# A change to a kernel

A Trainium2 kernel in Tile. Each change is traced through the code before it is run; then its result is given, and at the end why.

## The inputs

From the reference program:

~~~python
kernel_name = 'mk_xattn_seq_d4_seqx_r4_5dce55'
~~~

The reference program's inputs, by name, type and shape:

~~~text
x: float32 [2, 1024, 288]
ctx_1152: float32 [2, 154, 288]
mask_BxSxS2_ff0: float32 [2, 1024, 154]
L0_xattn_ln1_g: float32 [288]
L0_xattn_ln1_b: float32 [288]
L0_xattn_wq1: float32 [288, 288]
L0_xattn_bq1: float32 [288]
L0_xattn_wk1: float32 [288, 288]
L0_xattn_bk1: float32 [288]
L0_xattn_wv1: float32 [288, 288]
L0_xattn_bv1: float32 [288]
L0_xattn_wo1: float32 [288, 288]
L0_xattn_bo1: float32 [288]
L0_xattn_ln2_g: float32 [288]
L0_xattn_ln2_b: float32 [288]
L0_xattn_wq2: float32 [288, 288]
L0_xattn_bq2: float32 [288]
L0_xattn_wk2: float32 [288, 288]
L0_xattn_bk2: float32 [288]
L0_xattn_wv2: float32 [288, 288]
L0_xattn_bv2: float32 [288]
L0_xattn_wo2: float32 [288, 288]
L0_xattn_bo2: float32 [288]
L0_xattn_ln3_g: float32 [288]
L0_xattn_ln3_b: float32 [288]
L0_xattn_wfc1: float32 [1152, 288]
L0_xattn_bfc1: float32 [1152]
L0_xattn_wfc2: float32 [288, 1152]
L0_xattn_bfc2: float32 [288]
L1_xattn_ln1_g: float32 [288]
L1_xattn_ln1_b: float32 [288]
L1_xattn_wq1: float32 [288, 288]
L1_xattn_bq1: float32 [288]
L1_xattn_wk1: float32 [288, 288]
L1_xattn_bk1: float32 [288]
L1_xattn_wv1: float32 [288, 288]
L1_xattn_bv1: float32 [288]
L1_xattn_wo1: float32 [288, 288]
L1_xattn_bo1: float32 [288]
L1_xattn_ln2_g: float32 [288]
L1_xattn_ln2_b: float32 [288]
L1_xattn_wq2: float32 [288, 288]
L1_xattn_bq2: float32 [288]
L1_xattn_wk2: float32 [288, 288]
L1_xattn_bk2: float32 [288]
L1_xattn_wv2: float32 [288, 288]
L1_xattn_bv2: float32 [288]
L1_xattn_wo2: float32 [288, 288]
L1_xattn_bo2: float32 [288]
L1_xattn_ln3_g: float32 [288]
L1_xattn_ln3_b: float32 [288]
L1_xattn_wfc1: float32 [1152, 288]
L1_xattn_bfc1: float32 [1152]
L1_xattn_wfc2: float32 [288, 1152]
L1_xattn_bfc2: float32 [288]
L2_xattn_Wq: float32 [288, 288]
L2_xattn_Wk: float32 [288, 288]
L2_xattn_Wv: float32 [288, 288]
L2_xattn_Wo: float32 [288, 288]
L2_xattn_Wk_vip: float32 [288, 288]
L2_xattn_Wv_vip: float32 [288, 288]
L2_xattn_Wo_vip: float32 [288, 288]
L3_xattn_Wq: float32 [288, 288]
L3_xattn_Wk: float32 [288, 288]
L3_xattn_Wv: float32 [288, 288]
L3_xattn_Wo: float32 [288, 288]
L3_xattn_Wk_vip: float32 [288, 288]
L3_xattn_Wv_vip: float32 [288, 288]
L3_xattn_Wo_vip: float32 [288, 288]
~~~

## The kernel

This version passes the check below. Parts that the changes do not touch are left out, as marked.

~~~python
import math
from contextlib import ExitStack
import concourse.bass as bass
import concourse.tile as tile
from concourse import mybir
from concourse._compat import with_exitstack
from concourse.masks import make_identity
F32 = mybir.dt.float32
BF16 = mybir.dt.bfloat16
AF = mybir.ActivationFunctionType
ALU = mybir.AluOpType
AX = mybir.AxisListType
P = 128
B, S, C, T = 2, 1024, 288, 154
H, D = 16, 18
FF = 1152
NCH = B * S // P
HC = 4
HQ = HC * P
KC = 96
TK = 77
NVIP = 68
NTXT = T - NVIP
G = 4
VS = D + 1
VW = H * VS + 16
MAGIC = 12582912.0
SCALE = 1.0 / math.sqrt(D)
Q_PARTS = (2, 1, 0, 1, 0, 0)
K_PARTS = (0, 1, 2, 0, 1, 0)
KR = len(Q_PARTS) * D
KM = KR + 12
FT = (0, 108, 180)
FR = 6 * D
NZ = 12
CZ = C + NZ
KZ = CZ // 3
FZ = 1170
KF = FZ // 10
ATTEND = 3
@with_exitstack
def tile_xattn(ctx: ExitStack, tc: tile.TileContext, ins: dict, out: bass.AP):
    nc = tc.nc
    PSUM = bass.MemoryType.PSUM
    const = ctx.enter_context(tc.tile_pool(name="const", bufs=1))
    work = ctx.enter_context(tc.tile_pool(name="work", bufs=2))
    small = ctx.enter_context(tc.tile_pool(name="small", bufs=4))
    dram = ctx.enter_context(
        tc.tile_pool(name="dram", bufs=4, space=bass.MemoryType.DRAM)
    )
    ps_x = ctx.enter_context(tc.tile_pool(name="ps_x", bufs=3, space=PSUM))
    ps_s = ctx.enter_context(tc.tile_pool(name="ps_s", bufs=1, space=PSUM))
    ps_o = ctx.enter_context(tc.tile_pool(name="ps_o", bufs=1, space=PSUM))
    ps_m = ctx.enter_context(tc.tile_pool(name="ps_m", bufs=2, space=PSUM))
    ident = const.tile([P, P], F32, name="ident")
    make_identity(nc, ident)
    ident16 = const.tile([P, P], BF16, name="ident16")
    nc.vector.tensor_copy(ident16, ident)
    neghalf = const.tile([P, HC], F32, name="neghalf")
    nc.vector.memset(neghalf, -0.5)
    nmagic = const.tile([P, 1], F32, name="nmagic")
    nc.vector.memset(nmagic, -MAGIC)
    ones4 = const.tile([P, 4], F32, name="ones4")
    nc.vector.tensor_reduce(
        ones4, ident[:, KR:KM].rearrange("p (j k) -> p j k", k=3), AX.X, ALU.add
    )
    ones22 = ones4.rearrange("p (j r) -> p j r", r=2)
    def head_rows(kt, heads, nt):
        for q in range(heads // 4):
            nc.gpsimd.tensor_copy(
                kt[96:P, 4 * q : 4 * q + 4, :],
                ones4[96:P, :].unsqueeze(2).to_broadcast([P - 96, 4, nt]),
            )
    def pair_rows(kt):
        ktv = kt.rearrange("p (q j) t -> p q j t", j=2)
        for q in range(H // 2):
            for n, (k0, k1) in enumerate(((0, NTXT), (NTXT, T))):
                nc.gpsimd.tensor_copy(
                    ktv[96:P, q, :, k0:k1],
                    ones22[96:P, :, n : n + 1].to_broadcast([P - 96, 2, k1 - k0]),
                )
    x = const.tile([P, NCH, C], F32, name="x")
    xd = ins["x"].rearrange("b (n p) c -> p (b n) c", p=P)
    od = out.rearrange("b (n p) c -> p (b n) c", p=P)
    for n in range(NCH):
        nc.sync.dma_start(out=x[:, n, :], in_=xd[:, n, :])
    def heads(ap):
        return ap.rearrange("p (h d) -> p h d", d=D)
    def big(name):
        return work.tile([P, FF], F32, tag="big", name=name, bufs=3)
    def bf(name):
        return work.tile([P, 3 * HQ], BF16, tag="bf", name=name, bufs=3)
    def row512(name):
        return work.tile([P, HQ], F32, tag="row512", name=name, bufs=3)
    def mm(name, dtype=F32):
        n = 512 if dtype == F32 else 1024
        return ps_m.tile([P, n], dtype, tag="mm", name=name)
    def wide(name, dtype=F32):
        n = 1024 if dtype == F32 else 2048
        return ps_s.tile([P, n], dtype, tag="s", name=name)
    def view(ap, **kw):
        names = list(kw)
        return ap.rearrange(f"p ({' '.join(names)}) -> p {' '.join(names)}", **kw)
    ctxT = const.tile([KC, 3, B * T], F32, name="ctxT")
    cx = big("cx")
    cxv = view(cx[:TK], n=4, c=C)
    nc.gpsimd.dma_start(
        out=cxv, in_=ins["ctx_1152"].rearrange("b (n p) c -> p (b n) c", p=TK)
    )
    for n in range(4):
        pt = mm("ctx_t")
        ptv = view(pt[:KC, 0 : 3 * TK], k=3, t=TK)
        for k in range(3):
            nc.tensor.transpose(
                ptv[:, k, :], cxv[:, n, k * KC : (k + 1) * KC], ident[:TK, :TK]
            )
        nc.scalar.copy(ctxT[:, :, n * TK : (n + 1) * TK], ptv)
    def load_row(dst, name):
        nc.gpsimd.dma_start(out=dst, in_=ins[name].partition_broadcast(P))
    def load_ln(pre, n):
        t = wpool.tile([P, 2, C], F32, tag="ln", name=f"{pre}ln{n}", bufs=3)
        load_row(t[:, 0, :], f"{pre}ln{n}_g")
        load_row(t[:, 1, :], f"{pre}ln{n}_b")
        return t
    def load_f32(pool, name, bufs):
        t = pool.tile([KC, 3, C], F32, tag="c3", name=name, bufs=bufs)
        nc.gpsimd.dma_start(out=t, in_=ins[name].rearrange("(k p) o -> p k o", p=KC))
        return t
    def load_col(dst, b_name):
        for n, f in enumerate(FT):
            nc.sync.dma_start(
                out=dst[:, n : n + 1], in_=ins[b_name][f : f + FR].unsqueeze(1)
            )
    def three(eng, parts, r):
        for k, part in enumerate(parts):
            eng.tensor_copy(part, r)
            if k < 2:
                eng.tensor_tensor(r, r, part, ALU.subtract)
    def quantise_rows(w, bias, n, width, pad, name):
        rows = w.shape[0]
        wm = small.tile([rows, 10, 3], F32, tag="wstat", name=name, bufs=2)
        mx, mn, sw, rs, am, mg, u, zw, z, be = (wm[:, j, 0:n] for j in range(10))
        nc.vector.tensor_reduce(mx, w, AX.X, ALU.max)
        nc.vector.tensor_reduce(mn, w, AX.X, ALU.min)
        nc.vector.tensor_tensor(sw, mx, mn, ALU.subtract)
        nc.vector.tensor_scalar(sw, sw, 1.0 / 255.0, 1e-8, ALU.mult, ALU.add)
        nc.vector.reciprocal(rs, sw)
        nc.vector.scalar_tensor_tensor(am, mn, -1.0, mx, ALU.mult, ALU.max)
        nc.vector.tensor_tensor(am, am, rs, ALU.mult)
        nc.vector.tensor_scalar(mg, am, 4194304.0, MAGIC, ALU.is_lt, ALU.mult)
        nc.vector.tensor_tensor(u, mn, rs, ALU.mult)
        nc.vector.scalar_tensor_tensor(u, u, -1.0, mg, ALU.mult, ALU.add)
        nc.vector.tensor_tensor(u, u, mg, ALU.subtract)
        nc.vector.tensor_scalar(zw, u, 128.0, None, ALU.subtract)
        for j in range(n):
            c = slice(j, j + 1)
            nc.vector.tensor_scalar(
                w[:, j, :], w[:, j, :], rs[:, c], mg[:, c], ALU.mult, ALU.add
            )
            nc.vector.tensor_scalar(
                w[:, j, :], w[:, j, :], mg[:, c], zw[:, c], ALU.subtract, ALU.add
            )
        q = bf(f"{name}q")
        qv = view(q[:rows, 0 : n * (width + pad)], n=n, i=width + pad)
        nc.gpsimd.tensor_scalar(qv[:, :, 0:width], w, 127.0, -128.0, ALU.min, ALU.max)
        def col(k):
            return qv[:, :, width + k]
# ... lines 168 to 179 left out
    def new_row(name):
        return wpool.tile([P, C], F32, tag="row", name=name, bufs=8)
    def scale_row(row, cols, name):
        pb = mm(f"{name}p")
        for n, c in enumerate(cols):
            nc.tensor.matmul(
                pb[:, n * KC : (n + 1) * KC],
                lhsT=c.to_broadcast([KC, P]),
                rhs=ident[:KC, :KC],
                start=True,
                stop=True,
            )
        nc.scalar.copy(row, pb[:, 0:C])
    def transpose_weight(qv, rows, name):
        qw = wpool.tile([KZ, 3, 3, FR], BF16, tag="qw", name=f"{name}t", bufs=11)
        qw = qw[:, :, :, 0:rows]
        for k in range(3):
            pt = mm(f"{name}pt", BF16)
            ptv = view(pt[:KZ, 0 : 3 * rows], n=3, o=rows)
            for n in range(3):
                nc.tensor.transpose(
                    ptv[:, n, :], qv[:, n, k * KZ : (k + 1) * KZ], ident16[:rows, :rows]
                )
            nc.vector.tensor_copy(qw[:, k, :, :], ptv)
        return qw
    def bias_cols(b_name, spans, name):
        t = small.tile([FR, 3], F32, tag="bias", name=name, bufs=2)
        for n, (f0, f1) in enumerate(spans):
            nc.sync.dma_start(
                out=t[: f1 - f0, n : n + 1], in_=ins[b_name][f0:f1].unsqueeze(1)
            )
        return t
    def prep(w_name, b_name, row0=0):
        name = f"{w_name}_{row0}"
        row = new_row(f"{name}row")
        spans = [(row0 + n * KC, row0 + (n + 1) * KC) for n in range(3)]
        bias = bias_cols(b_name, spans, f"{name}b")[:KC]
        wv = view(big(f"{name}w")[:KC, 0 : 3 * C], n=3, i=C)
        nc.sync.dma_start(
            out=wv,
# ... lines 220 to 225 left out
    def prep_T(w_name, b_name, scaled=False):
        name = w_name
        col = wpool.tile([FR, 3], F32, tag="col", name=f"{name}col", bufs=5)
        bias = bias_cols(b_name, [(f, f + FR) for f in FT], f"{name}b")
        wv = view(big(f"{name}w")[:FR, 0 : 3 * C], n=3, i=C)
        for n, f in enumerate(FT):
            nc.sync.dma_start(out=wv[:, n, :], in_=ins[w_name][f : f + FR, :])
        qv, sw = quantise_rows(wv, bias, 3, C, NZ, f"{name}s")
        qw = transpose_weight(qv, FR, name)
        nc.vector.tensor_scalar(col, sw, SCALE if scaled else 1.0, None, ALU.mult)
        return qw, col
    def prep_fc2(pre):
        name = f"{pre}wfc2"
        row = new_row(f"{name}row")
        qw = wpool.tile([KF, 10, C], BF16, tag="fc2", name=f"{name}t")
        spans = [(n * KC, (n + 1) * KC) for n in range(3)]
        bias = bias_cols(f"{pre}bfc2", spans, f"{name}b")[:KC]
        cols = []
        for n in range(3):
# ... lines 245 to 258 left out
            c = wpool.tile([KC, 1], F32, tag="fc2col", name=f"{name}c{n}", bufs=3)
# ... lines 260 to 263 left out
    def quantise(h, q, s, n, width, name):
        st = small.tile([P, 4, HC], F32, tag="qstat", name=name)
        am, rs, qs, r = (st[:, j, 0:n] for j in range(4))
        nc.vector.tensor_reduce(am, h, AX.X, ALU.max, apply_absolute_value=True)
        nc.vector.tensor_scalar(s, am, 1.0 / 127.0, 1e-8, ALU.mult, ALU.add)
        nc.vector.reciprocal(rs, s)
        def cols(k0, k1):
            return q[:, :, width + k0 : width + k1]
        nc.gpsimd.tensor_copy(cols(9, 12), rs.unsqueeze(2).to_broadcast([P, n, 3]))
# ... lines 273 to 294 left out
    def ln_quantise(c0, ln, eps, s, name):
        st = small.tile([P, HC, 6], F32, tag="bn", name=f"{name}st")
        mv = small.tile([P, HC, 2], F32, tag="mv", name=f"{name}mv")
        rstd = small.tile([P, HC], F32, tag="rstd", name=f"{name}r")
# ... lines 299 to 305 left out
        shift = small.tile([P, HC], F32, tag="shift", name=f"{name}sh")
        nc.vector.scalar_tensor_tensor(
            shift.unsqueeze(2), mv[:, :, 0:1], -1.0, rstd.unsqueeze(2), ALU.mult, ALU.mult
        )
        h = view(big(f"{name}h"), c=HC, w=C)
        for c in range(HC):
            nc.scalar.activation(
# ... lines 313 to 317 left out
            )
        for j, op in ((0, ALU.mult), (1, ALU.add)):
            nc.gpsimd.tensor_tensor(
                h, h, ln[:, j : j + 1, :].to_broadcast([P, HC, C]), op
            )
        q = view(bf(f"{name}q")[:, 0 : HC * CZ], c=HC, w=CZ)
        quantise(h, q, s, HC, C, f"{name}qs")
        return q
    def transposed(q, name):
        qT = view(bf(f"{name}qT")[:KZ], k=3, t=HQ)
        for c0 in range(0, HC, 2):
            ptv = view(mm(f"{name}pt", BF16)[:KZ, 0 : 6 * P], k=3, t=2 * P)
            for c in range(2):
                for k in range(3):
                    nc.tensor.transpose(
                        ptv[:, k, c * P : (c + 1) * P],
                        q[:, c0 + c, k * KZ : (k + 1) * KZ],
# ... lines 335 to 338 left out
    def matmul3(ps, lhs, rhs):
        for k in range(3):
            nc.tensor.matmul(ps, lhsT=lhs(k), rhs=rhs(k), start=(k == 0), stop=(k == 2))
    def quant_linear(qT, c, w, s, dst, name, shape=lambda ap: ap):
        qw, row = w
        ps = mm(name)[:, 0:C]
        matmul3(
            ps,
            lambda k: qT[:, k, c * P : (c + 1) * P],
            lambda k: qw[:, k, :, :],
        )
        nc.vector.scalar_tensor_tensor(
            dst, shape(ps), s, shape(row), ALU.mult, ALU.mult
        )
    def add_to_x(n, t):
        nc.gpsimd.tensor_tensor(x[:, n, :], x[:, n, :], t, ALU.add)
    def tmp(name):
        return work.tile([P, C], F32, tag="tmp", name=name, bufs=3)
    def out_linear(a, c0, w, name):
        s = small.tile([P, HC], F32, tag="s", name=f"{name}s")
        q = view(bf(f"{name}q")[:, 0 : HC * CZ], c=HC, w=CZ)
        quantise(a, q, s, HC, C, f"{name}qs")
        qT = transposed(q, name)
        for c in range(HC):
            t = tmp(f"{name}t")
            quant_linear(qT, c, w, s[:, c : c + 1], t, f"{name}mm")
            add_to_x(c0 + c, t)
    def token_scales(s, name):
        pb = mm(f"{name}p")
        for c in range(HC):
            nc.tensor.matmul(
                pb[:FR, c * P : (c + 1) * P],
                lhsT=s[:, c : c + 1].to_broadcast([P, FR]),
                rhs=ident,
                start=True,
                stop=True,
            )
        sb = work.tile([FR, HQ], F32, tag="sb", name=name, bufs=1)
        nc.scalar.copy(sb, pb[:FR, :])
        return sb
    def split(y, bias, nt, name):
        st = work.tile([FR, 3, HQ], BF16, tag="parts", name=f"{name}st")[:, :, 0:nt]
        if bias is None:
            nc.scalar.copy(st[:, 0, :], y)
            nc.gpsimd.tensor_tensor(y, y, st[:, 0, :], ALU.subtract)
        else:
            nc.scalar.activation(st[:, 0, :], y, AF.Identity, bias=bias, scale=1.0)
            nc.vector.scalar_tensor_tensor(
                y, y, bias, st[:, 0, :], ALU.add, ALU.subtract
            )
        nc.scalar.copy(st[:, 1, :], y)
        nc.gpsimd.tensor_tensor(st[:, 2, :], y, st[:, 1, :], ALU.subtract)
        return st
    def new_rows(name, tag="rows"):
        return dram.tile([3, C, HQ], BF16, tag=tag, name=name)
    def put(rows, st, n, nt):
        skip = 2 * D if n == 2 else 0
        nc.sync.dma_start(
            out=rows[:, FT[n] + skip : FT[n] + FR, 0:nt].rearrange("k f t -> f k t"),
            in_=st[skip:],
        )
    def get(rows, nt, order, dst):
        for g in range(G):
            get_group(rows, g, nt, order, dst(g))
    def get_group(rows, g, nt, order, d):
        for slot, part in enumerate(order):
            nc.sync.dma_start(
                out=d[slot * D : (slot + 1) * D],
                in_=rows[part, 4 * D * g : 4 * D * (g + 1), 0:nt].rearrange(
                    "(j d) t -> d j t", d=D
                ),
            )
    def linear_T(qT, w, sb, rows, name):
        qw, col = w
        for n in range(3):
            ps = mm(name)[:FR, :]
            matmul3(ps, lambda k: qw[:, k, n, :], lambda k: qT[:, k, :])
            y = row512(f"{name}y")[:FR]
            nc.vector.scalar_tensor_tensor(
                y, ps, col[:, n : n + 1], sb, ALU.mult, ALU.mult
            )
            put(rows, split(y, None, HQ, name), n, HQ)
            yield 2
    def query_tile(name, tag):
        return work.tile([P, 4, HQ], BF16, tag=tag, name=name, bufs=3)
    def store_maxima(nm, R, qt, name):
        t = small.tile([P, HC, 4, R, 3], BF16, tag="mparts", name=f"{name}t", bufs=3)
        three(nc.gpsimd, [t[:, :, :, :, k] for k in range(3)], nm)
        yield
        n = R * 12
        pt = mm(f"{name}pt", BF16)
        for c in range(HC):
            nc.tensor.transpose(
                pt[:n, c * P : (c + 1) * P],
                t[:, c].rearrange("p j r k -> p (j r k)"),
                ident16,
            )
        row = small.tile([24, HQ], BF16, tag="mrow", name=f"{name}r", bufs=2)
        nc.scalar.copy(row[:n], pt[:n, 0:HQ])
        for a in range(R):
            n = 4 // R
            nc.scalar.dma_start(
                out=qt[KR:KM, n * a : n * (a + 1), :],
                in_=row[12 * a : 12 * (a + 1)].unsqueeze(1).to_broadcast([12, n, HQ]),
            )
    def new_maxima(R, name):
        t = small.tile([P, HC, 4, 2], F32, tag="nm", name=name, bufs=3)
        return t[:, :, :, 0:R]
    def self_maxima(qt, kt, name):
        nm = new_maxima(1, f"{name}n")
        def unit(j, c):
            sp = view(wide(name), a=2, k=512)
            for a in range(2):
                nc.tensor.matmul(
                    sp[:, a, :],
                    lhsT=qt[:KR, j, c * P : (c + 1) * P],
                    rhs=kt[:KR, j, a * 512 : (a + 1) * 512],
                    start=True,
                    stop=True,
                )
            nc.vector.tensor_reduce(
                nm[:, c, j, :],
                sp.rearrange("p a k -> p (a k)"),
                AX.X,
                ALU.max,
                negate=True,
            )
        units = [lambda j=j, c=c: unit(j, c) for j in range(4) for c in range(HC)]
        return units, store_maxima(nm, 1, qt, f"{name}s")
    def cross_maxima(qt, g, kt, spans, mask, pool, name):
        nm = new_maxima(len(spans), f"{name}n")
        def unit(c):
            sp = view(wide(name), a=2, k=512)
            for j in range(4):
                nc.tensor.matmul(
                    sp[:, j // 2, (j % 2) * T : (j % 2 + 1) * T],
                    lhsT=qt[:KR, j, c * P : (c + 1) * P],
                    rhs=kt[:KR, 4 * g + j, :],
                    start=True,
                    stop=True,
                )
            logits = sp[:, :, 0 : 2 * T].rearrange("p a (b k) -> p a b k", k=T)
            if mask is not None:
                lm = pool.tile([P, 2, 2, T], F32, tag="lm", name=f"{name}m")
                nc.vector.tensor_tensor(
                    lm,
                    logits,
                    mask[:, c : c + 1, :].unsqueeze(1).to_broadcast([P, 2, 2, T]),
                    ALU.add,
                )
                logits = lm
            for n, (k0, k1) in enumerate(spans):
                nc.vector.tensor_reduce(
                    nm[:, c, :, n : n + 1].rearrange("p (a b) o -> p a (b o)", a=2),
                    logits[:, :, :, k0:k1],
                    AX.X,
                    ALU.max,
                    negate=True,
                )
        units = [lambda c=c: unit(c) for c in range(HC)]
        return units, store_maxima(nm, len(spans), qt, f"{name}s")
    def weights_unit(qt, rows, j, keys, kn, maskT, name):
        sp = ps_x.tile([P, HQ], F32, tag="x", name=name)[:kn]
        nc.tensor.matmul(sp, lhsT=keys(j), rhs=qt[:rows, j, :], start=True, stop=True)
        e = work.tile([P, HQ], F32, tag="e", name=f"{name}e", bufs=8)[:kn]
        src = sp
        if maskT is not None:
            nc.vector.tensor_tensor(e, sp, maskT, ALU.add)
            src = e
        nc.scalar.activation(e, src, AF.Exp)
        return e
    def columns(v, h):
        return v[:, h * VS : h * VS + 32]
    def follow(one, other):
        one, other = (getattr(i, "ins", i) for i in (one, other))
        tc.add_manual_dep(
            one,
            other.name,
            mybir.DependencyInfo(
                mybir.DependencyClass.NoSync, mybir.DependencyReason.DATA
            ),
            reason="kept together",
        )
    def strips(po, pairs, start, stop):
        last = None
        for i in reversed(range(4)):
            lhsT, rhs = pairs[i]
            made = nc.tensor.matmul(
                po[32 * i : 32 * i + 32, :], lhsT=lhsT, rhs=rhs, start=start, stop=stop
            )
            if last is not None:
                follow(made, last)
            last = made
    def heads_back(po, name):
        oT = row512(f"{name}T")
        nc.scalar.copy(oT, po)
        pt = mm(f"{name}pt")
        for c in range(HC):
            nc.tensor.transpose(
                pt[:, c * P : (c + 1) * P], oT[:, c * P : (c + 1) * P], ident
            )
        ptv = pt.rearrange("p (c i e) -> p c i e", c=HC, i=4)
        rec = small.tile([P, HC, 4], F32, tag="rec", name=f"{name}rec")
        nc.vector.reciprocal(rec.unsqueeze(3), ptv[:, :, :, D : D + 1])
        return ptv, rec
    def attend(qt, g, key_tiles, a, name, bank=None, eager=False):
        if bank is None:
            po = ps_o.tile([P, HQ], F32, tag="o", name=f"{name}o")
        else:
            po = bank(f"{name}o")
        made = {}
        def weigh(m):
            es, v = made.pop(m)
            strips(
                po,
                [(columns(v, 4 * g + j), es[j]) for j in range(4)],
                m == 0,
                m == len(key_tiles) - 1,
            )
        def step(m, half):
            keys, kn, v, maskT = key_tiles[m]
            if half == 0:
                if m - 1 in made:
                    weigh(m - 1)
                made[m] = [], v
            for j in (2 * half, 2 * half + 1):
                made[m][0].append(
                    weights_unit(qt, KM, j, keys, kn, maskT, f"{name}s")
                )
            if half == 1 and eager:
                weigh(m)
        def end():
            if made:
                weigh(len(key_tiles) - 1)
            ptv, rec = heads_back(po, f"{name}o")
            av = a().rearrange("p c (g i d) -> p c g i d", g=G, i=4)
            nc.vector.tensor_tensor(
                av[:, :, g, :, :],
                ptv[:, :, :, 0:D],
                rec.unsqueeze(3).to_broadcast([P, HC, 4, D]),
                ALU.mult,
            )
        todo = [
            lambda m=m, half=half: step(m, half)
            for m in range(len(key_tiles))
            for half in range(2)
        ]
        return todo, end
    def attend_pairs(qt, g, keys, vs, zeroed, outs, new, name):
        made = {}
        def exps(j, n):
            k0, k1 = ((0, NTXT), (NTXT, T))[n]
            made[j, n] = weights_unit(
                qt, KM, j, lambda j: keys(j)[:, k0:k1], k1 - k0, None, f"{name}s"
            )
        def weigh(j0):
            h0 = 4 * g + j0
            po = ps_o.tile([P, HQ], F32, tag="o", name=f"{name}o")
            strips(
# ... lines 598 to 602 left out
                ],
                True,
                True,
            )
            t = row512(f"{name}T")
            nc.vector.transpose(t, po)
            tv = t.rearrange("p (b e) -> p b e", e=32)
            rec = small.tile([P, HQ // 32, 1], F32, tag="rec", name=f"{name}rec")
            nc.vector.reciprocal(rec, tv[:, :, D : D + 1])
            z = zeroed[len(outs) % len(zeroed)]
            nc.vector.tensor_tensor(
                z.rearrange("p (b e) -> p b e", e=32)[:, :, 0:D],
                tv[:, :, 0:D],
                rec.to_broadcast([P, HQ // 32, D]),
                ALU.mult,
            )
            o = new(f"{name}p")
            nc.vector.transpose(o, z)
            outs.append(o)
        def step(j0, n, j):
            if (j0, n, j) == (2, 0, 1):
                weigh(0)
            exps(j0 + j, n)
        todo = [
            lambda j0=j0, n=n, j=j: step(j0, n, j)
            for j0 in (0, 2)
            for n in range(2)
            for j in range(2)
        ]
        return todo, lambda: weigh(2)
    def nothing():
        pass
    def run(steps, first=0, rest=None, lag=1):
        def maxima(i):
            return steps[i][1]() if i < len(steps) else ([], None)
        units, store = maxima(0)
        for u in units:
            u()
            if first:
                yield first
        for _ in store:
            if first:
                yield first
        ends = []
        for i, (pre, _, products, post) in enumerate(steps):
            pre()
            units, store = maxima(i + 1)
            todo, end = products()
            early = len(todo) - (rest or max(1, len(todo) // 8))
            for n, p in enumerate(todo):
                p()
                for k, u in enumerate(units):
                    if k * early // len(units) == n:
                        u()
                if n == 0:
                    for e in ends:
                        e()
                if units and n >= early - 1 and (n - early + 1) % lag == 0:
                    next(store, None)
                if n + 1 < len(todo):
                    yield ATTEND
            ends = [end, post]
            if i + 1 == len(steps):
                end()
                post()
            yield ATTEND
    def v_heads(v):
        return v[:, 0 : H * VS].rearrange("p (h e) -> p h e", e=VS)[:, :, 0:D]
    def prep_a(pre, w):
        w["ln"] = load_ln(pre, 1)
        w["k"] = prep_T(f"{pre}wk1", f"{pre}bk1")
        yield 8
        w["v"] = prep(f"{pre}wv1", f"{pre}bv1")
        yield 8
        w["q"] = prep_T(f"{pre}wq1", f"{pre}bq1", scaled=True)
        yield 8
        w["o"] = prep(f"{pre}wo1", f"{pre}bo1")
        yield 8
    def prep_b(pre, w):
        bk = wpool.tile([FR, 3], F32, tag="col", name=f"{pre}bk", bufs=5)
        for n, f in enumerate(FT):
            nc.sync.dma_start(
                out=bk[:, n : n + 1], in_=ins[f"{pre}bk2"][f : f + FR].unsqueeze(1)
            )
        bv = wpool.tile([P, C], F32, tag="bv", name=f"{pre}bv", bufs=1)
        load_row(bv, f"{pre}bv2")
        w.update(ln=load_ln(pre, 2), bk=bk, bv=bv, pre=pre)
        w["q"] = prep_T(f"{pre}wq2", f"{pre}bq2", scaled=True)
        yield 8
        w["o"] = prep(f"{pre}wo2", f"{pre}bo2")
        yield 8
    def prep_c(pre, w):
        w["ln"] = load_ln(pre, 3)
        w["1"] = []
        for j in range(FF // C):
            w["1"].append(prep(f"{pre}wfc1", f"{pre}bfc1", j * C))
            yield 8
        w["2"] = prep_fc2(pre)
        yield 20
    class SelfAttention:
        def __init__(self, w, b, name):
            self.w, self.b, self.name = w, b, name
        def prepare(self):
            w, b, name = self.w, self.b, self.name
            self.k = [new_rows(f"{name}kr{hf}", "krows") for hf in range(2)]
            self.q = [new_rows(f"{name}qr{hf}", "qrows") for hf in range(2)]
            self.v = dram.tile([S // P, P, VW], F32, tag="vrows", name=f"{name}vr", bufs=2)
            for hf in range(2):
                c0 = b * 8 + hf * HC
                s = small.tile([P, HC], F32, tag="st", name=f"{name}st")
                q = ln_quantise(c0, w["ln"], 1e-6, s, f"{name}l")
                yield 8
                qT = transposed(q, f"{name}t")
                sb = token_scales(s, f"{name}sb")
                yield 2
                yield from linear_T(qT, w["k"], sb, self.k[hf], f"{name}k")
                for c in range(HC):
                    n = hf * HC + c
                    v = vstage[n % 2]
                    quant_linear(
                        qT, c, w["v"], s[:, c : c + 1], v_heads(v), f"{name}v", heads
                    )
                    nc.sync.dma_start(out=self.v[n], in_=v)
                yield 3
                yield from linear_T(qT, w["q"], sb, self.q[hf], f"{name}q")
        def load_values(self):
            self.vt = []
            for n in range(S // P):
                v = apool.tile([P, VW], F32, tag="v", name=f"{self.name}v{n}", bufs=S // P)
                nc.sync.dma_start(out=v, in_=self.v[n])
                self.vt.append(v)
        def load_keys(self, g):
            for hf in range(2):
                get_group(
                    self.k[hf], g, HQ, K_PARTS, kts[g % 2][:, :, hf * HQ : (hf + 1) * HQ]
                )
        def load_queries(self, g, hf):
            t = query_tile(f"{self.name}qT", "qT")
            get_group(self.q[hf], g, HQ, Q_PARTS, t)
            return t
    def self_attention(layers):
        keys_of = [(i, g) for i in range(len(layers)) for g in range(G)]
        order = [(i, g, hf) for i, g in keys_of for hf in range(2)]
        qts, outs = {}, {}
        def fetch(n):
            if n < len(order):
                i, g, hf = order[n]
                qts[n] = layers[i].load_queries(g, hf)
        def fetch_keys(n):
            if n < len(keys_of):
                i, g = keys_of[n]
                layers[i].load_keys(g)
        fetch_keys(0)
        fetch(0)
        fetch(1)
        steps = []
        for n, (i, g, hf) in enumerate(order):
            L = layers[i]
            def pre(n=n, i=i, g=g, hf=hf, L=L):
                if g == 0:
                    if hf == 0:
                        L.load_values()
                    outs[i, hf] = apool.tile(
                        [P, HC, C], F32, tag="a", name=f"{L.name}a", bufs=2
                    )
                if g < G - 1:
                    fetch(n + 2)
                    if hf == 0:
                        fetch_keys(n // 2 + 1)
                elif hf == 1:
                    fetch_keys(n // 2 + 1)
                    fetch(n + 1)
                    fetch(n + 2)
            def maxima(n=n, g=g, L=L):
                return self_maxima(qts[n], kts[g % 2], f"{L.name}mx")
            def products(n=n, i=i, g=g, hf=hf, L=L):
                return attend(
                    qts[n],
                    g,
                    [
                        (
                            lambda j, m=m: kts[g % 2][: KM, j, m * P : (m + 1) * P],
                            P,
                            L.vt[m],
                            None,
                        )
                        for m in range(S // P)
                    ],
                    lambda: outs[i, hf],
                    f"{L.name}at",
                )
            def post(i=i, g=g, hf=hf, L=L):
                if g == G - 1:
                    out_linear(outs[i, hf], L.b * 8 + hf * HC, L.w["o"], f"{L.name}o")
            steps.append((pre, maxima, products, post))
        return run(steps)
    def context_key(rows, n, b, parts, bias, name):
        ps = mm(f"{name}p")[:FR, 0:T]
        for wk, k0, k1 in parts:
            matmul3(
                ps[:, k0:k1],
                lambda k: wk[:, k, FT[n] : FT[n] + FR],
                lambda k: ctxT[:, k, b * T + k0 : b * T + k1],
            )
        y = row512(f"{name}y")[:FR, 0:T]
        nc.vector.tensor_copy(y, ps)
        put(rows, split(y, None if bias is None else bias[:, n : n + 1], T, name), n, T)
    def context_values(v, kn, at, wv, bias, name):
        ps = mm(f"{name}p")[:kn, 0:C]
        matmul3(ps, lambda k: ctxT[:, k, at : at + kn], lambda k: wv[:, k, :])
        if bias is not None:
            nc.vector.tensor_tensor(v_heads(v), heads(ps), heads(bias[:kn, :]), ALU.add)
        else:
            nc.vector.tensor_copy(v_heads(v), heads(ps))
    def cross_attention(w, b, name):
        kT = bpool.tile([P, H, T], BF16, tag="kT", name=f"{name}kT")
# ... lines 819 to 826 left out
        v = bpool.tile([TK, 2, VW], F32, tag="v", name=f"{name}v")
# ... lines 828 to 832 left out
        def load_mask(hf):
            masks[hf] = bpool.tile([P, HC, T], F32, tag="mask", name=f"{name}m")
            nc.sync.dma_start(
                out=masks[hf],
                in_=ins["mask_BxSxS2_ff0"][b, hf * HQ : (hf + 1) * HQ, :].rearrange(
                    "(c p) t -> p c t", p=P
                ),
            )
        def transpose_mask(hf):
            maskTs[hf] = bpool.tile([TK, 2, HQ], F32, tag="maskT", name=f"{name}mT")
            for kc in range(2):
                pt = mm(f"{name}mp")
                for c in range(HC):
                    nc.tensor.transpose(
                        pt[:TK, c * P : (c + 1) * P],
                        masks[hf][:, c, kc * TK : (kc + 1) * TK],
                        ident,
                    )
                nc.scalar.copy(maskTs[hf][:, kc, :], pt[:TK, :])
        def queries(hf):
            s = small.tile([P, HC], F32, tag="st", name=f"{name}st")
            q = ln_quantise(b * 8 + hf * HC, w["ln"], 1e-5, s, f"{name}l")
            yield 8
            qT = transposed(q, f"{name}t")
            sb = token_scales(s, f"{name}sb")
            rows.append(new_rows(f"{name}qr"))
            yield 2
            yield from linear_T(qT, w["q"], sb, rows[hf], f"{name}q")
        def fetch(n):
            if n < 2 * G:
                qts[n] = query_tile(f"{name}qT", "qTb")
                get_group(rows[n // G], n % G, HQ, Q_PARTS, qts[n])
# ... lines 865 to 873 left out
            def pre(n=n):
                fetch(n + 2)
                if n == G - 1:
                    load_mask(1)
                elif n == G:
                    transpose_mask(1)
            def maxima(n=n, hf=hf, g=g):
                return cross_maxima(
                    qts[n], g, kT, [(0, T)], masks[hf], bpool, f"{name}mx"
                )
            def out(hf=hf):
                if hf not in outs:
                    outs[hf] = view(big(f"{name}a"), c=HC, w=C)
                return outs[hf]
            def products(n=n, hf=hf, g=g, out=out):
                return attend(
                    qts[n],
                    g,
                    [
                        (
                            lambda j, m=m: kT[:KM, 4 * g + j, m * TK : (m + 1) * TK],
                            TK,
                            v[:, m, :],
                            maskTs[hf][:, m, :],
                        )
                        for m in range(2)
                    ],
                    out,
                    f"{name}at",
                    mm,
                    True,
                )
            def post(hf=hf, g=g):
                if g == G - 1:
                    out_linear(outs[hf], b * 8 + hf * HC, w["o"], f"{name}o")
            steps.append((pre, maxima, products, post))
        yield from run(steps, 2)
    def feed_forward(w, b, name):
        qw2, row2 = w["2"]
        for hf in range(2):
            c0 = b * 8 + hf * HC
            s1 = small.tile([P, HC], F32, tag="st", name=f"{name}st")
# ... lines 916 to 920 left out
            def linear(c):
                hs[c] = big(f"{name}h")
                for j, wj in enumerate(w["1"]):
                    quant_linear(
                        qT,
                        c,
                        wj,
                        s1[:, c : c + 1],
                        hs[c][:, j * C : (j + 1) * C],
                        f"{name}f",
                    )
            def gelu(c):
                a = nc.scalar.activation(hs[c + 1], hs[c + 1], AF.Gelu)
                follow(nc.scalar.activation(hs[c], hs[c], AF.Gelu), a)
            def integers(c):
                s = small.tile([P, HC], F32, tag="s", name=f"{name}s")[:, 0:1]
                g = bf(f"{name}g")[:, 0:FZ]
                nc.gpsimd.memset(g[:, FF + NZ : FZ], 0.0)
                quantise(hs[c].unsqueeze(1), g.unsqueeze(1), s, 1, FF, f"{name}qs")
                gs[c] = g, s
# ... lines 941 to 981 left out
    class Plain:
        def __init__(self, pool, pre, last):
            self.pool, self.pre, self.last, self.name = pool, pre, last, pre
            self.kT, self.v = {}, {}
        def load(self, n, tag, bufs):
            t = self.pool.tile([KC, 3, C], F32, tag=tag, name=f"{self.name}{n}", bufs=bufs)
            nc.gpsimd.dma_start(
                out=t, in_=ins[self.pre + n].rearrange("(k p) o -> p k o", p=KC)
            )
            return t
        def load_weights(self):
# ... lines 993 to 996 left out
            self.wo = self.pool.tile([P, H // 2, C], F32, tag="wo", name=f"{self.name}wo", bufs=2)
# ... lines 998 to 1005 left out
        def context(self, b):
            name = self.name
            kT = self.pool.tile([P, H, T], BF16, tag="kT", name=f"{name}kT", bufs=3)
# ... lines 1009 to 1023 left out
            for w, k0, k1 in (("Wv", 0, NTXT), ("Wv_vip", NTXT, T)):
                v = self.pool.tile([k1 - k0, VW], F32, tag=f"v{k0}", name=f"{name}v", bufs=3)
# ... lines 1026 to 1030 left out
        def queries(self, i, rows):
            name = self.name
            xT = self.pool.tile([KC, 3, HQ], F32, tag="xT", name=f"{name}xT", bufs=2)
            for c in range(HC):
                pt = mm(f"{name}xtp")
                ptv = view(pt[:KC, 0 : 3 * P], k=3, t=P)
                for k in range(3):
                    nc.tensor.transpose(
                        ptv[:, k, :], x[:, i * HC + c, k * KC : (k + 1) * KC], ident
                    )
                nc.scalar.copy(xT[:, :, c * P : (c + 1) * P], ptv)
                yield
            for n in range(3):
                ps = mm(f"{name}q")[:FR, :]
                matmul3(
                    ps,
                    lambda k: self.wq[:, k, FT[n] : FT[n] + FR],
                    lambda k: xT[:, k, :],
                )
                y = row512(f"{name}y")[:FR]
                nc.vector.tensor_scalar(y, ps, SCALE, None, ALU.mult)
                put(rows, split(y, None, HQ, f"{name}q"), n, HQ)
                yield
        def out(self, i, pairs):
            for c in range(HC):
                n = i * HC + c
                ps = mm(f"{self.name}o")[:, 0:C]
                for t, pair in enumerate(pairs):
                    nc.tensor.matmul(
                        ps,
                        lhsT=pair[:, c * P : (c + 1) * P],
# ... lines 1062 to 1064 left out
                    )
                nc.vector.tensor_tensor(x[:, n, :], ps, x[:, n, :], ALU.add)
                if self.last:
                    nc.sync.dma_start(out=od[:, n, :], in_=x[:, n, :])
    def plain_layers():
        NB = NCH // HC
        with tc.tile_pool(name="plain", bufs=1) as pool:
            zeroed = []
            for n in range(2):
                z = pool.tile([P, HQ], F32, name=f"zeroed{n}")
                nc.gpsimd.memset(z, 0.0)
                zeroed.append(z)
            layers = [Plain(pool, L2, False), Plain(pool, L3, True)]
            blocks = [(L, i) for L in layers for i in range(NB)]
            rows, qts = {}, {}
            def new_pair(name):
                return pool.tile([P, HQ], F32, tag="pair", name=name, bufs=2 * G + 2)
            def queries(k):
                rows[k] = new_rows(f"{blocks[k][0].name}r")
                return blocks[k][0].queries(blocks[k][1], rows[k])
            def fetch(n):
                if n < len(blocks) * G:
                    k, g = divmod(n, G)
                    qts[n] = query_tile(f"{blocks[k][0].name}qT", "qT")
                    get_group(rows[k], g, HQ, Q_PARTS, qts[n])
            steps = []
            for k, (L, i) in enumerate(blocks):
                pairs = []
                for g in range(G):
                    n = k * G + g
                    def pre(n=n):
                        fetch(n + 2)
                    def maxima(n=n, g=g, L=L, b=i // 2):
                        return cross_maxima(
                            qts[n],
                            g,
                            L.kT[b],
                            [(0, NTXT), (NTXT, T)],
                            None,
                            pool,
                            f"{L.name}mx",
                        )
                    def products(n=n, g=g, L=L, b=i // 2, pairs=pairs):
                        return attend_pairs(
                            qts[n],
                            g,
                            lambda j: L.kT[b][:KM, 4 * g + j, :],
                            L.v[b],
                            zeroed,
                            pairs,
                            new_pair,
                            f"{L.name}at",
                        )
                    def post(g=g, L=L, i=i, pairs=pairs):
                        if g == G - 1:
                            L.out(i, pairs)
                    steps.append((pre, maxima, products, post))
            contexts = {0: (layers[0], 1), 2: (layers[1], 0), 3: (layers[1], 1)}
            layers[0].load_weights()
            drain(queries(0))
            fetch(0)
            fetch(1)
            drain(layers[0].context(0))
            side = []
            for n, _ in enumerate(run(steps, rest=3, lag=2)):
                k, at = divmod(n, 8 * G)
                if at == 1:
                    side = [queries(k + 1)] if k + 1 < len(blocks) else []
                    if k in contexts:
                        L, b = contexts[k]
                        if b == 0:
                            L.load_weights()
                        side.append(L.context(b))
                    side = chain(*side)
                if at % 2:
                    next(side, None)
    def drain(gen):
        for _ in gen:
            pass
    def chain(*gens):
        for g in gens:
            yield from g
    def beside(main, n_main, side, n_side):
        done = 0
        for i in range(n_main):
            next(main)
            while done is not None and 7 * n_main * done < 8 * (i + 1) * n_side:
                weight = next(side, None)
                done = None if weight is None else done + weight
    L0, L1, L2, L3 = (f"L{n}_xattn_" for n in range(4))
    with (
        tc.tile_pool(name="wpool", bufs=1) as wpool,
        tc.tile_pool(name="bpool", bufs=1) as bpool,
        tc.tile_pool(name="apool", bufs=1) as apool,
    ):
        kts = []
        for n in range(2):
            kt = apool.tile([P, 4, S], BF16, name=f"kT{n}")
            head_rows(kt, 4, S)
            kts.append(kt)
        vstage = []
        for n in range(2):
            v = apool.tile([P, VW], F32, name=f"vstage{n}")
            nc.gpsimd.memset(v, 1.0)
            vstage.append(v)
        wa, wb, wc = ([{}, {}] for _ in range(3))
        layers = [
            SelfAttention(wa[n], b, f"{pre}a") for n, pre in enumerate((L0, L1)) for b in range(B)
        ]
        def rest(n, b):
            pre = (L0, L1)[n]
            return chain(
                cross_attention(wb[n], b, f"{pre}b"), feed_forward(wc[n], b, f"{pre}c")
            )
        drain(prep_a(L0, wa[0]))
        drain(layers[0].prepare())
        main = self_attention(layers)
        sides = (
            (chain(layers[1].prepare(), prep_b(L0, wb[0]), prep_c(L0, wc[0])), 118),
            (chain(rest(0, 0), prep_a(L1, wa[1]), layers[2].prepare()), 294),
            (chain(rest(0, 1), layers[3].prepare(), prep_b(L1, wb[1])), 278),
            (chain(prep_c(L1, wc[1]), rest(1, 0)), 264),
        )
        for side, n in sides:
            beside(main, 128, side, n)
            drain(side)
        drain(rest(1, 1))
    plain_layers()
_BLOCK = (
    "ln1_g ln1_b wq1 bq1 wk1 bk1 wv1 bv1 wo1 bo1 ln2_g ln2_b wq2 bq2 wk2 bk2 wv2 bv2 "
    "wo2 bo2 ln3_g ln3_b wfc1 bfc1 wfc2 bfc2"
).split()
_PLAIN = "Wq Wk Wv Wo Wk_vip Wv_vip Wo_vip".split()
_INS = (
    ["x", "ctx_1152", "mask_BxSxS2_ff0"]
    + [f"L{n}_xattn_{k}" for n in (0, 1) for k in _BLOCK]
    + [f"L{n}_xattn_{k}" for n in (2, 3) for k in _PLAIN]
)
_TRANSPOSED = {f"L{n}_xattn_{k}" for n in (0, 1) for k in ("wk2", "wv2")} | {
    f"L{n}_xattn_{k}" for n in (2, 3) for k in _PLAIN
}
def kernel(**inputs):
    import numpy as _np
    import concourse.bacc as _bacc
    import concourse.tile as _tile
    from concourse import mybir as _mybir
    from concourse.bass_utils import run_bass_kernel_spmd as _run
    nc = _bacc.Bacc("TRN2", target_bir_lowering=False, num_devices=1)
    arrays, args = {}, {}
    for name in _INS:
# ... lines 1215 to 1219 left out
        args[name] = nc.dram_tensor(
            f"in_{name}_dram", a.shape, _mybir.dt.from_np(a.dtype), kind="ExternalInput"
        ).ap()
    out = nc.dram_tensor("out_0_dram", (B, S, C), F32, kind="ExternalOutput").ap()
# ... lines 1224 to 1228 left out
~~~

## The check

Each version is built for the chip and then run in the instruction-level simulator with its race detector on. The run must end, and the outputs must be finite and agree with the reference within bounds. A version can fail by a data race, a semaphore race, a deadlock, NaN or inf, wrong values, a read of memory that it has not written, or a refusal by the build. The simulator fills memory that was never written with NaN and refuses most reads of bytes that still belong to an earlier tile. Tile gives a tile its slot at its first write; tiles of one tag take their slots in the order in which the code first writes them, while other ready work may be reordered; a deadlock over slots is found when the kernel is built. The race detector takes semaphore waits and drains, with what follows from them, as order. Queue order serves between TensorE's matmuls and transposes, except in the row-tile case below; on another engine it does not order a compute instruction's write after an earlier compute instruction's read, whatever the distance. It also counts as data races, when nothing orders them, two engines on one PSUM bank and 32-partition quadrant, reads included; two matmuls from different row tiles of one tiling mode into one bank and quadrant; and two Pool instructions in which different Q7 cores both read or both write the same 16 partitions, the cores being counted from each operand's start partition. A wait on an engine's compute instruction covers its earlier compute instructions. Most reads of SBUF or PSUM bytes last written under another tensor's name are refused, padding included.

## Change 1, to the kernel above

~~~diff
--- before.py
+++ after.py
@@ -42,6 +42,7 @@
 def tile_xattn(ctx: ExitStack, tc: tile.TileContext, ins: dict, out: bass.AP):
     nc = tc.nc
     PSUM = bass.MemoryType.PSUM
+    ctx.enter_context(tc.block(schedule_with_timeline_sim=True))
     const = ctx.enter_context(tc.tile_pool(name="const", bufs=1))
     work = ctx.enter_context(tc.tile_pool(name="work", bufs=2))
     small = ctx.enter_context(tc.tile_pool(name="small", bufs=4))
@@ -49,7 +50,7 @@
         tc.tile_pool(name="dram", bufs=4, space=bass.MemoryType.DRAM)
     )
     ps_x = ctx.enter_context(tc.tile_pool(name="ps_x", bufs=3, space=PSUM))
-    ps_s = ctx.enter_context(tc.tile_pool(name="ps_s", bufs=1, space=PSUM))
+    ps_s = ctx.enter_context(tc.tile_pool(name="ps_s", bufs=2, space=PSUM))
     ps_o = ctx.enter_context(tc.tile_pool(name="ps_o", bufs=1, space=PSUM))
     ps_m = ctx.enter_context(tc.tile_pool(name="ps_m", bufs=2, space=PSUM))
     ident = const.tile([P, P], F32, name="ident")
@@ -95,9 +96,8 @@
     def mm(name, dtype=F32):
         n = 512 if dtype == F32 else 1024
         return ps_m.tile([P, n], dtype, tag="mm", name=name)
-    def wide(name, dtype=F32):
-        n = 1024 if dtype == F32 else 2048
-        return ps_s.tile([P, n], dtype, tag="s", name=name)
+    def logits(name):
+        return ps_s.tile([P, 512], F32, tag="s", name=name)
     def view(ap, **kw):
         names = list(kw)
         return ap.rearrange(f"p ({' '.join(names)}) -> p {' '.join(names)}", **kw)
@@ -422,7 +422,7 @@
     def query_tile(name, tag):
         return work.tile([P, 4, HQ], BF16, tag=tag, name=name, bufs=3)
     def store_maxima(nm, R, qt, name):
-        t = small.tile([P, HC, 4, R, 3], BF16, tag="mparts", name=f"{name}t", bufs=3)
+        t = small.tile([P, HC, 4, R, 3], BF16, tag="mparts", name=f"{name}t", bufs=2)
         three(nc.gpsimd, [t[:, :, :, :, k] for k in range(3)], nm)
         yield
         n = R * 12
@@ -445,57 +445,58 @@
         t = small.tile([P, HC, 4, 2], F32, tag="nm", name=name, bufs=3)
         return t[:, :, :, 0:R]
     def self_maxima(qt, kt, name):
+        halves = small.tile([P, 2, HC, 4, 1], F32, tag="nmh", name=f"{name}h", bufs=1)
         nm = new_maxima(1, f"{name}n")
-        def unit(j, c):
-            sp = view(wide(name), a=2, k=512)
-            for a in range(2):
+        def unit(j, c, a):
+            sp = logits(name)
+            nc.tensor.matmul(
+                sp,
+                lhsT=qt[:KR, j, c * P : (c + 1) * P],
+                rhs=kt[:KR, j, a * 512 : (a + 1) * 512],
+                start=True,
+                stop=True,
+            )
+            nc.vector.tensor_reduce(
+                halves[:, a, c, j, :], sp, AX.X, ALU.max, negate=True
+            )
+        def store():
+            nc.vector.tensor_tensor(nm, halves[:, 0], halves[:, 1], ALU.min)
+            yield from store_maxima(nm, 1, qt, f"{name}s")
+        units = [
+            lambda j=j, c=c, a=a: unit(j, c, a)
+            for j in range(4)
+            for c in range(HC)
+            for a in range(2)
+        ]
+        return units, store()
+    def cross_maxima(qt, g, kt, spans, mask, pool, name):
+        nm = new_maxima(len(spans), f"{name}n")
+        def unit(c, a):
+            sp = logits(name)
+            for j in range(2):
                 nc.tensor.matmul(
-                    sp[:, a, :],
-                    lhsT=qt[:KR, j, c * P : (c + 1) * P],
-                    rhs=kt[:KR, j, a * 512 : (a + 1) * 512],
+                    sp[:, j * T : (j + 1) * T],
+                    lhsT=qt[:KR, 2 * a + j, c * P : (c + 1) * P],
+                    rhs=kt[:KR, 4 * g + 2 * a + j, :],
                     start=True,
                     stop=True,
                 )
-            nc.vector.tensor_reduce(
-                nm[:, c, j, :],
-                sp.rearrange("p a k -> p (a k)"),
-                AX.X,
-                ALU.max,
-                negate=True,
-            )
-        units = [lambda j=j, c=c: unit(j, c) for j in range(4) for c in range(HC)]
-        return units, store_maxima(nm, 1, qt, f"{name}s")
-    def cross_maxima(qt, g, kt, spans, mask, pool, name):
-        nm = new_maxima(len(spans), f"{name}n")
-        def unit(c):
-            sp = view(wide(name), a=2, k=512)
-            for j in range(4):
-                nc.tensor.matmul(
-                    sp[:, j // 2, (j % 2) * T : (j % 2 + 1) * T],
-                    lhsT=qt[:KR, j, c * P : (c + 1) * P],
-                    rhs=kt[:KR, 4 * g + j, :],
-                    start=True,
-                    stop=True,
+            of = sp[:, 0 : 2 * T].rearrange("p (j k) -> p j k", k=T)
+            if mask is not None:
+                lm = pool.tile([P, 2, T], F32, tag="lm", name=f"{name}m", bufs=2)
+                nc.vector.tensor_tensor(
+                    lm, of, mask[:, c : c + 1, :].to_broadcast([P, 2, T]), ALU.add
                 )
-            logits = sp[:, :, 0 : 2 * T].rearrange("p a (b k) -> p a b k", k=T)
-            if mask is not None:
-                lm = pool.tile([P, 2, 2, T], F32, tag="lm", name=f"{name}m")
-                nc.vector.tensor_tensor(
-                    lm,
-                    logits,
-                    mask[:, c : c + 1, :].unsqueeze(1).to_broadcast([P, 2, 2, T]),
-                    ALU.add,
-                )
-                logits = lm
+                of = lm
             for n, (k0, k1) in enumerate(spans):
                 nc.vector.tensor_reduce(
-                    nm[:, c, :, n : n + 1].rearrange("p (a b) o -> p a (b o)", a=2),
-                    logits[:, :, :, k0:k1],
+                    nm[:, c, 2 * a : 2 * a + 2, n],
+                    of[:, :, k0:k1],
                     AX.X,
                     ALU.max,
                     negate=True,
                 )
-        units = [lambda c=c: unit(c) for c in range(HC)]
+        units = [lambda c=c, a=a: unit(c, a) for c in range(HC) for a in range(2)]
         return units, store_maxima(nm, len(spans), qt, f"{name}s")
     def weights_unit(qt, rows, j, keys, kn, maskT, name):
         sp = ps_x.tile([P, HQ], F32, tag="x", name=name)[:kn]
@@ -648,7 +649,7 @@
             pre()
             units, store = maxima(i + 1)
             todo, end = products()
-            early = len(todo) - (rest or max(1, len(todo) // 8))
+            early = len(todo) - (rest or max(1, len(todo) // 4))
             for n, p in enumerate(todo):
                 p()
                 for k, u in enumerate(units):
@@ -1148,7 +1149,8 @@
         done = 0
         for i in range(n_main):
             next(main)
-            while done is not None and 7 * n_main * done < 8 * (i + 1) * n_side:
+            late = 8 * (i + 2) > 7 * n_main
+            while done is not None and (late or 7 * n_main * done < 8 * (i + 1) * n_side):
                 weight = next(side, None)
                 done = None if weight is None else done + weight
     L0, L1, L2, L3 = (f"L{n}_xattn_" for n in range(4))
@@ -1181,9 +1183,9 @@
         main = self_attention(layers)
         sides = (
             (chain(layers[1].prepare(), prep_b(L0, wb[0]), prep_c(L0, wc[0])), 118),
-            (chain(rest(0, 0), prep_a(L1, wa[1]), layers[2].prepare()), 294),
-            (chain(rest(0, 1), layers[3].prepare(), prep_b(L1, wb[1])), 278),
-            (chain(prep_c(L1, wc[1]), rest(1, 0)), 264),
+            (chain(rest(0, 0), prep_a(L1, wa[1]), layers[2].prepare()), 302),
+            (chain(rest(0, 1), layers[3].prepare(), prep_b(L1, wb[1])), 286),
+            (chain(prep_c(L1, wc[1]), rest(1, 0)), 272),
         )
         for side, n in sides:
             beside(main, 128, side, n)
~~~

### Trace

1. The hunks, in order.
 - `tc.block(schedule_with_timeline_sim=True)` is entered before all pools.
 - `ps_s` goes from `bufs=1` to `bufs=2`. `wide` (two banks) becomes `logits` (`[P, 512]` F32, one bank), still tag `s`.
 - `mparts` goes from 3 to 2 slots.
 - `self_maxima` gains `halves` (tag `nmh`, bufs 1) and 32 units, plus a `store` generator taking a min.
 - `cross_maxima` has 8 units of two heads each. `lm` is `[P, 2, T]`, bufs 2.
 - `run` uses `len(todo) // 4`.
 - `beside` gains `late`.
 - The weights of sides 1 to 3 rise by 8.

2. PSUM space. `ps_x` takes 3 banks, `ps_s` 2 x 1, `ps_o` 1, `ps_m` 2: 8 in all. Before it was 3 + 2 + 1 + 2 = 8. The bank count fits exactly.

3. SBUF space. `nmh` holds 2*4*4*1*4 = 128 B. `mparts` gives back one slot of up to 4*4*2*3*2 = 192 B. `lm` was 2*2*154*4 = 2464 B once and is now 1232 B twice. Growth is nil unless rounding differs slightly.

4. Names. `wide` is gone; its printed callers were the two maxima functions, and both now call `logits(name)`. Does a local `logits` shadow the function in `cross_maxima`? The new local is `of`, so the closure finds the function. Calls in left-out lines cannot be seen.

5. Values in `self_maxima`. Each unit multiplies 108 rows into `sp` 128x512, one bank, and reduces to `halves[:, a, c, j, :]`, `[P, 1]`. The first unit is j=0, c=0, a=0; the middle one k=16 is j=2, c=0, a=0; the last is j=3, c=3, a=1. All 2*4*4 cells are written. `store` takes `min(-max0, -max1)`, which is -max over 1024 keys. `halves[:, 0]` is `[P, 4, 4, 1]`, equal to `nm`'s shape. Both inputs are in SBUF and start at partition 0, so the Vector operands are legal.

6. Is `halves` read before it is full? `store()` is a generator, so its body waits for the first `next`. `todo` has 16 entries, so `early` = 12. Units are emitted when `k * 12 // 32 == n`: k=0..2 at n=0, k=16..18 at n=6, k=30,31 at n=11. The first `next(store)` comes at n=11, after that trip's units. The second, with transposes and DMA, is at n=12. Later nexts return None. Before the first step, `for _ in store` drains after all units. So all cells precede the min, and the rows KR:KM of the next `qt` are emitted before its products.

7. Can one slot of `nmh` deadlock? The next `halves` is first written at n=0 of the following step, four loop trips after the min at n=11 was emitted. Only the main stream uses the tag. The release depends on nothing later in code; closed by `nc.vector.tensor_tensor(nm, halves[:, 0], halves[:, 1], ALU.min)`. The self `nm` is now first written at the min and lives a shorter time than before.

8. `cross_maxima`. For a=1, j=1 the query head is `2 * a + j` = 3 and the key head 4g+3; columns are 154..307 of 512. Both matmuls use `start=True`; the second clears the bank's bits on these quadrants, but neither group accumulates further, so the data of the first stay. The mask `[P, 1, T]` broadcasts to `[P, 2, T]`, one PSUM input and one SBUF input. The output `nm[:, c, 2a:2a+2, n]` is `[P, 2]`, matching the reduction of `[P, 2, k]`. With R = 2 in the plain layers both n are written. All four heads and four c are covered by 8 units.

9. Cross schedule. Four products give `early` = 3, as before; units `k * 3 // 8` fall at n=0,1,2 (3, 3, 2), and the store at n=2 and 3. Plain: `rest=3` gives `early` = 5, units `k*5//8` end at k=7, n=4; the store runs at n=4 and 6. All stores complete within their step.

10. Two slots of `mparts`. A main tile is live from n=11 to n=12 and a side tile from n=2 to n=3 of its step. Could a third be written while two are open? Between the main's two nexts there is one `beside` trip, worth about 8*302/(7*128) = 2.7 weight, so at most two side yields. The side needs four yields between stores, so at most main plus one side tile are open. The exception is the trip that drains the side at once.

11. That trip: `8 * (i + 2) > 7 * 128` is first true at i=111 (904 > 896; i=110 gives 896, false). Main `next` i covers step i//16, n = i%16, so i=111 is n=15 of step 6. The main's store finished at n=12, so no main `mparts` tile is open. During the drain only side tiles alternate. The suspicion fails on that count.

12. Is the side complete before main needs it? Step 7's `pre`, at i=112, calls `fetch_keys(4)` and `fetch(8)` from the next layer. At i=111 the loop ends only when `done` is None, so the next layer's `k` and `q` rows exist and are written. The old test also had the side at its last yield by i=111, so code order there barely moves. Side 0: 2*(8+2+6+3+6) + 16 + 52 = 118, unchanged. A cross run yields 2 per first unit, so four more units add 8: 302, 286, 272 agree. Main has 32*16 = 512 yields, four times 128, so no `next(main)` overruns.

13. DRAM tiles. `krows` and `qrows` have `bufs=4`, two tiles per layer; layer 2's rows come after layer 0's last reads, which were emitted in the first phase. `vrows` has `bufs=2`, and layer 0's values were loaded before. The drain does not reach beyond one layer ahead.

14. `mm` slots. A cross `po` taken through `mm` stays open until its `end()`, and the other slot serves every transient tile. The main's transposes moved to n=12 take and release it within their own emission. The extra units use `ps_s`, where each tile is matmul then reduce. No cycle appears.

15. Does a different schedule break synchronisation? Tile derives the waits from traced accesses, so reordering keeps dependencies, and `strips` has its NoSync edges. The Trainium skill does not say how `tc.block` with this option behaves. The scheduling of slots under it is the one thing the printed lines cannot settle.

16. Weighing. Shapes, values, banks and emission order all close. The riskiest new access is the read of `halves` in `store`, closed by the units ending at n=11 before `next(store, None)`. The remaining risk is a slot deadlock or refusal under the new scheduling option. The forecast is a pass.

Verdict before the run: it passes the check (chance of passing: 77 in 100).

### Result

The version passed the check. It also gave the right result on a Trainium2 chip.

## Why change 1 passed

A near version produced NaN or inf:

~~~text
NonfiniteError: L1_xattn_aqr1_7963 has 36864 nan elements, 100%
~~~

From that version to this one (the hunks that bear on the fault; 5 others are left out):

~~~diff
--- before.py
+++ after.py
@@ -497,8 +498,4 @@
                 )
         units = [lambda c=c, a=a: unit(c, a) for c in range(HC) for a in range(2)]
-        dbg.append(nm)
-        if len(dbg) == 3:
-            nc.sync.dma_start(out=out[0, 0:P, 0:16], in_=dbg[0].rearrange("p c j r -> p (c j r)"))
-            nc.sync.dma_start(out=out[0, P:2*P, 0:16], in_=dbg[1].rearrange("p c j r -> p (c j r)"))
         return units, store_maxima(nm, len(spans), qt, f"{name}s")
     def weights_unit(qt, rows, j, keys, kn, maskT, name):
@@ -1153,5 +1150,6 @@
         for i in range(n_main):
             next(main)
-            while done is not None and 7 * n_main * done < 8 * (i + 1) * n_side:
+            late = 8 * (i + 2) > 7 * n_main
+            while done is not None and (late or 7 * n_main * done < 8 * (i + 1) * n_side):
                 weight = next(side, None)
                 done = None if weight is None else done + weight
@@ -1186,7 +1184,7 @@
         sides = (
             (chain(layers[1].prepare(), prep_b(L0, wb[0]), prep_c(L0, wc[0])), 118),
-            (chain(rest(0, 0), prep_a(L1, wa[1]), layers[2].prepare()), 294),
-            (chain(rest(0, 1), layers[3].prepare(), prep_b(L1, wb[1])), 278),
-            (chain(prep_c(L1, wc[1]), rest(1, 0)), 264),
+            (chain(rest(0, 0), prep_a(L1, wa[1]), layers[2].prepare()), 302),
+            (chain(rest(0, 1), layers[3].prepare(), prep_b(L1, wb[1])), 286),
+            (chain(prep_c(L1, wc[1]), rest(1, 0)), 272),
         )
         for side, n in sides:
~~~

The place most easily broken is the hand-off between `beside` streams. Main's `fetch(n + 2)` at trip 112 reads query rows that the side must already have put. Tile orders a read only after writes that come earlier in code, so the side must be finished at trip 111.

Splitting `cross_maxima` to `units = [lambda c=c, a=a: unit(c, a) ...]` makes 8 units. Under `run(steps, 2)` each yields 2, so a cross run yields 8 more.

The near version already had those units but kept 294. At trip 111 its test stops at `done` >= 294. Taking the total as 300 (the counts inside `feed_forward` are partly left out), the side stops at 294. That is before the three `put` calls of layer 2's last `linear_T`, worth 6. Trip 112 of this side is main step 15, whose `fetch(n + 2)` is `fetch(17)`: it then reads layer 2's `qr1` with nothing written.

The message fits: `L1_xattn_aqr1`, and 36864 = 72 x 512, one `get_group` read of `4 * D` rows, 100% NaN. The exact instruction is likely, not named.

Here `late` is first true at trip 111 (904 > 896) and runs the side to its end; 302 alone also runs it to its end there. Each alone should suffice (not run separately). The passing kernel was protected by four units matching 294. The deciding rule comes from the code and from the simulator's NaN fill.

The trace in hindsight. The forecast was right. Step 12 decided it: side complete at trip 111 before main's fetches, and 302, 286, 272 matching four extra units at 2 each.

Step 7 says "four loop trips after the min at n=11"; n=11 to the next n=0 is five. Step 10 says "The side needs four yields between stores"; in a cross run's first step it is three, from the opening store to n=2. Neither changes its conclusion.

Steps 12 and 14 lean on partly left-out cross and feed-forward bodies. Step 15 left `tc.block` scheduling open; the check settles that it builds and passes there, and the chip run gave the right result. The doubt of a slot deadlock is settled too.

To carry over. When a change alters how many times a generator yields and another stream is paced by a hand-written total, recount the total and check that the producer's last write comes before the consumer's first read in code order.
